# A change to a kernel

A Trainium2 kernel in raw Bass. Each change is traced through the code before it is run; then its result is given, and at the end why.

## The kernel

This version passes the check below. Parts that the changes do not touch are left out, as marked.

~~~python
from contextlib import ExitStack
import concourse.bass as bass
from concourse import mybir
from concourse.alu_op_type import AluOpType as ALU
F32 = mybir.dt.float32
I32 = mybir.dt.int32
ACT = mybir.ActivationFunctionType
AX_X = mybir.AxisListType.X
DVE_ENGINE = (mybir.EngineType.DVE,)
PE_ENGINE = (mybir.EngineType.PE,)
P = 128
N_NODES = 3125
N_EDGES = 50000
D = 128
D_EDGE = 64
TYPES = 6
EPS = 1e-5
NB = -(-N_NODES // P)
NPAD = NB * P
SORT_GROUPS = 7
SORT_BODY = 4 * SORT_GROUPS
EC = -(-N_EDGES // P // SORT_BODY) * SORT_BODY
SORT_ITERS = EC // SORT_BODY
EPAD = EC * P
NCH = -(-(N_EDGES + NB * (P - 1)) // P // 32) * 32
NS = NCH * P
BODY = 16
HALF = BODY // 2
BACK_BODY = 2 * BODY
BACK_PAIRS = BACK_BODY // 2
QUADS = BACK_BODY // 4
BACK_ITERS = NCH // BACK_BODY
PAIRS = BODY // 2
ITERS = NCH // BODY
LASTI = ITERS - 1
NCHX = NCH + BODY
FIELDS = 4
START = BODY
EW = 2 * D
REC = EW + FIELDS
HB = D + 2
ACCW = D + TYPES
ARENA = 36800
GROUPS = -(-NB // 4)
assert NCH % BODY == 0 and NCH % BACK_BODY == 0 and NCH // 4 <= P
assert NCH * P >= N_EDGES + NB * (P - 1) - (P - 1)
WEIGHTS = [("w1l", D), ("w1r", D), ("w2l", D), ("w2r", D), ("nw1", D), ("nw2", D), ("aw1", D), ("aw2", D),
           ("ewa", D), ("ewb", D), ("ew2t", D), ("w3", D), ("m0w1", 3 * D), ("m0w2", D), ("m1w1", 3 * D), ("m1w2", D),
           ("wl", TYPES * D), ("wr", TYPES * D), ("nb1", 1), ("nb2", 1), ("ab1", 1), ("ab2", 1), ("eb1", 1),
           ("eb2", 1)]
ROWS = [("b1", D), ("b2", D), ("ab2", D), ("b3", D), ("m0b1", D), ("m1b1", D), ("lb", 2 * TYPES * D),
        ("m0b2", D), ("m1b2", D), ("gamma", D), ("beta", D)]
def columns(parts):
    at, out = 0, {}
    for name, n in parts:
        out[name] = (at, at + n)
        at += n
    return out, at
W_AT, W_COLS = columns(WEIGHTS)
R_AT, R_COLS = columns(ROWS)
SPREAD = ["m0b2", "m1b2", "gamma", "beta"]
def gnn_kernel(nc, src, dst, etype, x, ea, wpack, rows, out):
    ctx = ExitStack()
    with ctx:
        def sb(name, shape, dt=F32):
            return ctx.enter_context(nc.sbuf_tensor(name, shape, dt))
        def sem(name):
            return ctx.enter_context(nc.semaphore(name))
        rec_dram = nc.dram_tensor("records", (NS + EPAD - N_EDGES, REC), F32).ap()
        hb_dram = nc.dram_tensor("backward_messages", (2 * NS, HB), F32).ap()
        h1_dram = nc.dram_tensor("table_h1", (NPAD, D), F32).ap()
        uw_dram = [nc.dram_tensor(f"table_uw{m}", (NPAD, 2 * D), F32).ap() for m in range(2)]
        y_dram = nc.dram_tensor("table_y", (NPAD * TYPES, D), F32).ap()
        x3_dram = nc.dram_tensor("table_x3", (NPAD, D), F32).ap()
        blk_dram = nc.dram_tensor("chunk_blocks", (2, NCH), I32).ap()
        rec_by_lane = rec_dram[0:NS, :].rearrange("(p c) r -> p c r", p=P)
        hb_by_lane = hb_dram[0:NS, :].rearrange("(p c) r -> p (c r)", p=P)
        w_sb = sb("weights", [P, W_COLS])
        r_sb = sb("bias_rows", [1, R_COLS])
        spread = sb("bias_spread", [P, len(SPREAD), D])
        def W(name, lo=0, n=None):
            a, b = W_AT[name]
            return w_sb[:, a + lo:(a + lo + n if n else b)]
        def R(name):
            a, b = R_AT[name]
            return r_sb[0:1, a:b]
        iota128 = sb("iota128", [P, P])
# ... lines 88 to 91 left out
        iota_t = sb("iota_types", [P, TYPES])
        chunk_no = sb("chunk_no", [P, 4])
        eps_col = sb("eps_col", [P, 1])
        we2 = sb("edge_to_hidden", [P, EW])
        wca = sb("node_to_table", [P, 2, 2, D])
        c_row = sb("hidden_bias_rows", [1, 2, D])
        wrs = sb("wr_sum", [P, D])
        l2_row = sb("l2_bias_row", [1, D])
        start = sb("first_chunks", [P, 2, NB])
        blkrow = sb("block_of_chunk", [1, 2, NCH], I32)
        dloc = sb("dst_local", [P, NCHX])
        sloc = sb("src_local", [P, NCHX])
        cw = sb("edge_weight", [P, NCHX])
        srcidx = sb("src_rows", [P, NCHX], I32)
        yidx = sb("y_rows", [P, NCHX], I32)
        posidx = sb("back_slots", [P, NCHX], I32)
        types1h = sb("types_onehot", [P, NCHX, TYPES])
        invdeg = sb("inv_degree", [P, NB])
        indeg = sb("in_degree", [P, NB])
        icnt = sb("inv_type_count", [P, NB, TYPES])
        srow = sb("sort_index_ring", [P, SORT_BODY], I32)
        gring = sb("gather_index_ring", [P, BODY], I32)
        pring = sb("scatter_index_ring", [P, BODY], I32)
        lane_row = sb("blank_slot_rows", [P, NCH])
        small = sb("small", [P, 8, NB])
        ints = sb("small_ints", [P, 2, NB], I32)
        arena = sb("arena", [P, ARENA])
        top = [0]
        def take(n):
            top[0] += n
            assert top[0] <= ARENA
            return arena[:, top[0] - n:top[0]]
        key_i = take(2 * EC).bitcast(I32).rearrange("p (k e) -> p k e", k=2)
        type_i = take(EC).bitcast(I32)
        tmp_i = take(2 * EC).bitcast(I32).rearrange("p (k e) -> p k e", k=2)
        fld = take(4 * EC).rearrange("p (k e) -> p k e", k=4)
        tmp_f = take(3 * EC).rearrange("p (k e) -> p k e", k=3)
        rec_row = take(EC).bitcast(I32)
        pad_row = take(EC)
# ... lines 131 to 136 left out
        rec_blank = take(REC)
        hb_blank = take(HB)
# ... lines 139 to 149 left out
        back_sq = gathered[:, 8 * 2 * P:16 * 2 * P].rearrange("p (n f) -> p n f", n=8)
        acc_odd = table[:, 0:NB * HB].rearrange("p (b f) -> p b f", b=NB)
        y_ring = table[:, 0:8 * TYPES * D].rearrange("p (n f) -> p n f", n=8)
        onehot = take(4 * 2 * P).rearrange("p (n k f) -> p n k f", n=4, k=2)
        ot_sb = take(4 * 2 * P).rearrange("p (n f) -> p n f", n=4)
        pre = take(2 * 2 * (2 * D + 2)).rearrange("p (n k f) -> p n k f", n=2, k=2)
        hf_sb = take(2 * 2 * D).rearrange("p (n k f) -> p n k f", n=2, k=2)
        hb_sb = take(PAIRS * 2 * HB).rearrange("p (n k f) -> p n k f", n=PAIRS, k=2)
        e_sb = take(2 * HALF * D).rearrange("p (h c f) -> p h c f", h=2, f=D)
        hb_in = arena[:, top[0] - (PAIRS * 2 * HB + 2 * HALF * D):][:, 0:QUADS * 4 * HB]\
            .rearrange("p (q c r) -> p q c r", q=QUADS, r=HB)
        take(max(QUADS * 4 * HB - (PAIRS * 2 * HB + 2 * HALF * D), 0))
        c6 = take(2 * TYPES).rearrange("p (k t) -> p k t", k=2)
        def flat(node):
            return node.rearrange("p b f -> p (b f)")
        banks = [ctx.enter_context(nc.psum_tensor(f"bank{i}", [P, 512], F32)) for i in range(8)]
        tr_ps, pre_ps, sum_ps, back_ps = banks[0:2], banks[2:6], banks[6:8], banks[2:6]
        keys_in = sem("keys_in")
        x_in = sem("x_in")
        w_in = sem("w_in")
        consts = sem("consts")
        const_links = sem("const_links")
        blanks = sem("blanks")
        blanks_out = sem("blanks_out")
        hb_blanks_out = sem("hb_blanks_out")
        rank_tot = sem("rank_tot")
        rank_sum = sem("rank_sum")
        map_ready = sem("map_ready")
        map_out = sem("map_out")
        map_in = sem("map_in")
        ranked = sem("ranked")
        ea_in = [sem(f"ea_in{g}") for g in range(SORT_GROUPS)]
        ea_turned = sem("ea_turned")
        ea_turned_out = sem("ea_turned_out")
        e_hid = sem("e_hid")
# ... lines 185 to 201 left out
            def __init__(self, groups, taker):
                self.groups, self.mm, self.out = groups, stage_mm, stage_out[taker]
                self.mm0, self.out0 = counted["mm"], counted[taker]
                counted["mm"] += groups
                counted[taker] += groups
                self.end = self.out0 + groups
        TABLE_GROUPS = -(-NB // 2)
        S = {name: Stage(groups, taker) for name, groups, taker in [
# ... lines 210 to 220 left out
        def blocks_of(g):
            return range(4 * g, min(4 * g + 4, NB))
        def width(g):
            return P * len(blocks_of(g))
        def span(t, g):
            return flat(t)[:, 512 * g:512 * g + width(g)]
        gathered_into = [sem(f"gathered_into{n}") for n in range(PAIRS)]
        sent_from = [sem(f"sent_from{n}") for n in range(PAIRS)]
        PER_PASS = 32 * ITERS
        rec_out = [[sent_from[g]] for g in range(SORT_GROUPS - 1)] + [sent_from[SORT_GROUPS - 1:SORT_GROUPS + 1]]
        assert SORT_GROUPS + 1 == PAIRS
        def per_body(g):
            return 16 * 4 // len(rec_out[g])
        class Linear:
            def __init__(self, name, number, rows_dram, index, counts=False, weighted=False, stored=0):
                self.gathered0 = number * PER_PASS
                self.rows, self.index, self.counts, self.weighted = rows_dram, index, counts, weighted
                self.stored = stored
                self.width = ACCW if counts else D
                self.idx_ready = sem(name + "_index_ready")
                self.gathered = gathered_into
                self.onehot = sem(name + "_onehot")
                self.mm = sem(name + "_mm")
                self.added = sem(name + "_added")
# ... lines 245 to 267 left out
        HOT_BY = {"act": range(0, BACK_PAIRS, 2), "pool": range(1, BACK_PAIRS, 4), "dve": range(3, BACK_PAIRS, 4)}
        def hot_count(who, i, n):
            return i * len(HOT_BY[who]) + (HOT_BY[who].index(n) + 1)
# ... lines 271 to 274 left out
        pass_d = Linear("d", 5, x3_dram, srcidx, stored=96)
        acc_clear = {p: sem(f"clear{k}") for k, p in enumerate([pass_a, pass_b, *layers, pass_c, pass_d])}
        norm_centred, norm_squared = sem("norm_centred"), sem("norm_squared")
        norm_var, norm_std = sem("norm_var"), sem("norm_std")
# ... lines 279 to 285 left out
        def _(sp):
            sp.dma_start(key_i[:, 0, :], src).then_inc(keys_in, 16)
            sp.dma_start(key_i[:, 1, :], dst).then_inc(keys_in, 16)
            sp.dma_start(type_i, etype).then_inc(keys_in, 16)
            sp.dma_start(w_sb[:, :], wpack).then_inc(w_in, 16)
            sp.dma_start(r_sb[:, :], rows).then_inc(w_in, 16)
            for k, name in enumerate(SPREAD):
                a, b = R_AT[name]
                sp.dma_start(spread[:, k, :], rows[0:1, a:b].to_broadcast([P, D])).then_inc(w_in, 16)
            sp.wait_ge(blanks, 3)
            sp.dma_start(rec_by_lane, rec_blank.unsqueeze(1).to_broadcast([P, NCH, REC])).then_inc(blanks_out, 16)
            def load_features(g, col):
                sp.dma_start(ea_sb[:, g, :],
                             ea.rearrange("(p e) f -> p (e f)", p=P)[:, bass.ds(col, 4 * D_EDGE)])\
                    .then_inc(ea_in[g], 16)
            for g in range(SORT_GROUPS):
                load_features(g, g * 4 * D_EDGE)
            sp.dma_start(hb_by_lane.rearrange("p (c r) -> p c r", r=HB),
                         hb_blank.unsqueeze(1).to_broadcast([P, NCH, HB])).then_inc(hb_blanks_out, 16)
            with sp.Fori(0, SORT_ITERS - 1) as i:
                for g in range(SORT_GROUPS):
                    sp.wait_ge(ea_turned, i * SORT_GROUPS + (g + 1))
                    load_features(g, (i + 1) * (SORT_BODY * D_EDGE) + g * 4 * D_EDGE)
            sp.wait_ge(map_ready, 2)
            for k in range(2):
                sp.dma_start(blk_dram[k].rearrange("(q c) -> q c", c=4),
                             ints[0:NCH // 4, k, 0:4]).then_inc(map_out, 16)
            sp.wait_ge(map_out, 32)
            sp.dma_start(blkrow[0:1, :, :], blk_dram.rearrange("(a k) c -> a k c", a=1)).then_inc(map_in, 16)
            for g in range(SORT_GROUPS):
                for sent in rec_out[g]:
                    sp.wait_ge(sent, per_body(g) * SORT_ITERS)
            for k in range(4):
                part = slice(k * NCH // 4, (k + 1) * NCH // 4)
                sp.dma_start(meta[:, part, :], rec_by_lane[:, part, EW:REC]).then_inc(meta_in, 16)
            sp.wait_ge(sort_done, 1)
            sp.wait_ge(hb_blanks_out, 16)
            sp.dma_start(nA, x.rearrange("(b p) f -> p b f", p=P)).then_inc(x_in, 16)
            sp.wait_ge(S["h1"].out, S["h1"].end)
            sp.dma_start(h1_dram.rearrange("(b p) f -> p b f", p=P), nD).then_inc(tables, 16)
            for L in layers:
                sp.wait_ge(S[f"uw{L.m}"].out, S[f"uw{L.m}"].end)
                table_v = uw_dram[L.m].rearrange("(b p) f -> p b f", p=P)
                sp.dma_start(table_v[:, :, 0:D], lt[:, :, D:2 * D]).then_inc(tables, 16)
                sp.dma_start(table_v[:, :, D:2 * D], lt[:, :, 0:D]).then_inc(tables, 16)
                def load_half(h, chunk):
                    sp.dma_start(e_sb[:, h, :, :], rec_by_lane[:, bass.ds(chunk, HALF), L.m * D:(L.m + 1) * D])\
                        .then_inc(L.loaded[h], 16)
                for h in range(2):
                    load_half(h, h * HALF)
                with sp.Fori(0, LASTI) as i:
                    for h in range(2):
                        sp.wait_ge(L.half, i * PAIRS + (4 * h + 4))
# ... lines 339 to 341 left out
                def load_quad(q, col):
                    sp.dma_start(hb_in[:, q, :, :].rearrange("p c r -> p (c r)"),
                                 hb_by_lane[:, bass.ds(col, 4 * HB)]).then_inc(L.b_in[q], 16)
                for q in range(QUADS):
                    load_quad(q, q * 4 * HB)
                with sp.Fori(0, BACK_ITERS - 1) as i:
                    for q in range(QUADS):
                        sp.wait_ge(L.b_mm, START + i * BACK_PAIRS + (2 * q + 2))
# ... lines 350 to 363 left out
        def _(pool):
            pool.memset(ones[:, :], 1.0).then_inc(const_links, 1)
            pool.memset(ident[:, :], 0.0).then_inc(const_links, 1)
            pool.memset(rec_blank, 0.0).then_inc(const_links, 1)
            pool.memset(hb_blank, 0.0).then_inc(const_links, 1)
            pool.memset(eps_col[:, :], EPS).then_inc(consts, 1)
            pool.iota(iota128[:, :], [[1, P]], base=0, channel_multiplier=0,
# ... lines 371 to 377 left out
            pool.iota(pad_row, [[1, EC]], base=0, channel_multiplier=EC,
                      allow_small_or_imprecise_dtypes=True).then_inc(consts, 1)
            pool.iota(lane_row[:, :], [[1, NCH]], base=NS, channel_multiplier=NCH,
                      allow_small_or_imprecise_dtypes=True).then_inc(lane_rows, 1)
            pool.wait_ge(const_links, 4)
            pool.memset(rec_blank[:, EW + 1:EW + 2], -1.0).then_inc(blanks, 1)
            pool.memset(hb_blank[:, D:D + 1], -1.0).then_inc(blanks, 1)
            pool.affine_select(out=ident[:, :], in_=ident[:, :], compare_op=ALU.not_equal, fill=1.0,
                               base=0, pattern=[[-1, P]], channel_multiplier=1).then_inc(consts, 1)
            pool.affine_select(out=tri[:, :], in_=ones[:, :], compare_op=ALU.is_ge, fill=0.0,
                               base=-1, pattern=[[1, P]], channel_multiplier=-1).then_inc(consts, 1)
            pool.memset(small[:, 7, :], 1.0).then_inc(blanks, 1)
            def passed():
                pool.sem_inc(waits_passed, 1)
            for counter in counters:
                pool.sem_inc(counter, START)
            pool.wait_ge(blanks_out, 16)
            with pool.Fori(0, SORT_ITERS) as i:
                for g in range(SORT_GROUPS):
                    pool.wait_ge(rec_ready, START + i * SORT_GROUPS + (g + 1))
                    passed()
                    for e in range(4 * g, 4 * g + 4):
                        pool.indirect_dma_start(
                            out=rec_dram, out_offset=bass.IndirectOffsetOnAxis(ap=srow[:, e:e + 1], axis=0),
                            in_=staging[:, e, :], in_offset=None).then_inc(rec_out[g][e % len(rec_out[g])], 16)
            def gather(p, rows, n, wide):
                for k in range(2):
                    pool.indirect_dma_start(
                        out=gat_sb[:, n, k, 0:wide], out_offset=None, in_=rows,
                        in_offset=bass.IndirectOffsetOnAxis(ap=gring[:, 2 * n + k:2 * n + k + 1], axis=0))\
                        .then_inc(p.gathered[n], 16)
            def linear(p):
                if p.stored:
                    pool.wait_ge(tables, p.stored)
                def body(i, prev):
                    for n in range(PAIRS):
                        if n % 4 == 0:
                            pool.wait_ge(p.idx_ready, i * 2 + (n // 4 + 1))
                            passed()
                        if prev is not None:
                            pool.wait_ge(p.mm, START + prev * PAIRS + (n + 1))
                            passed()
                        gather(p, p.rows, n, D)
# ... lines 421 to 424 left out
                def send(n, i):
                    if n % 4 == 0:
                        pool.wait_ge(L.pos_ready, i * 2 + (n // 4 + 1))
                        passed()
                    pool.wait_ge(L.relu, START + i * PAIRS + (n + 1))
                    passed()
                    for k in range(2):
                        pool.indirect_dma_start(
                            out=hb_dram,
                            out_offset=bass.IndirectOffsetOnAxis(ap=pring[:, 2 * n + k:2 * n + k + 1], axis=0),
                            in_=hb_sb[:, n, k, :], in_offset=None).then_inc(L.sent[n], 16)
# ... lines 436 to 454 left out
            def onehots_by_source(L):
                pool.wait_ge(L.mm, START + NCH // 2)
                pool.wait_ge(L.onehot, NCH // 2 + 2)
                with pool.Fori(0, BACK_ITERS) as i:
                    for n in HOT_BY["pool"]:
                        pool.wait_ge(L.b_in[n // 2], i * 16 + 16)
                        pool.wait_ge(L.b_mm, START + i * BACK_PAIRS + (n - 7))
                        passed()
                        for k in range(2):
                            last = pool.tensor_scalar(back_hot[:, n % 8, k, :], iota128[:, :],
                                                      hb_in[:, n // 2, 2 * (n % 2) + k, D:D + 1], None, ALU.is_equal)
                        last.then_inc(L.b_onehot["pool"], 1)
# ... lines 467 to 476 left out
        def _(act):
            def evacuate(name, dst_t, func=ACT.Copy, bias=None):
                st = S[name]
                for g in range(GROUPS):
                    act.wait_ge(st.mm, st.mm0 + g + 1)
                    src_ps = banks[g % 4][:, 0:width(g)]
                    if bias is None:
                        act.activation(span(dst_t, g), src_ps, func).then_inc(st.out, 1)
                    else:
                        act.activation(span(dst_t, g), src_ps, func, bias=bias).then_inc(st.out, 1)
            def onehots_by_source(L):
                mine = HOT_BY["act"]
                def scratch(at, k):
                    return back_sq[:, at, k * P:(k + 1) * P]
                def squares(i, at):
                    n = mine[at]
                    act.wait_ge(L.b_onehot["act"], START + i * len(mine) + (at - 3))
                    act.wait_ge(L.b_in[n // 2], i * 16 + 16)
                    for k in range(2):
                        last = act.activation(scratch(at, k), iota128[:, :], ACT.Square,
                                              scale=-1.0, bias=hb_in[:, n // 2, 2 * (n % 2) + k, D:D + 1])
                    last.then_inc(L.b_squares, 1)
                def relu_of(i, at):
                    n = mine[at]
                    act.wait_ge(L.b_squares, i * len(mine) + (at + 1))
                    act.wait_ge(L.b_mm, START + i * BACK_PAIRS + (n - 7))
                    act.activation(back_hot[:, n % 8, :, :].rearrange("p k f -> p (k f)"), back_sq[:, at, :],
                                   ACT.Relu, scale=-1.0, bias=ones[:, 0:1]).then_inc(L.b_onehot["act"], 1)
# ... lines 505 to 513 left out
            def norm(k):
                act.wait_ge(norm_centred, k + 1)
                act.activation(flat(nE), flat(nD), ACT.Square).then_inc(norm_squared, 1)
                act.wait_ge(norm_var, k + 1)
                act.activation(small[:, 2, :], small[:, 1, :], ACT.Sqrt, bias=eps_col[:, 0:1],
                               scale=1.0 / D).then_inc(norm_std, 1)
# ... lines 520 to 527 left out
            def features_out(i, g):
                act.wait_ge(ea_turned, i * SORT_GROUPS + (g + 1))
                act.wait_ge(e_hid, START + i * SORT_GROUPS + max(g - 1, 0))
                act.activation(ea_t[:, g % 2, :], banks[g % 2][:, 0:2 * P], ACT.Copy).then_inc(ea_turned_out, 1)
            def hidden_out(i, g):
                act.wait_ge(e_hid, START + i * SORT_GROUPS + (g + 1))
                act.wait_ge(e_mm, START + i * SORT_GROUPS + max(g - 1, 0))
                act.activation(hid_sb[:, g % 2, :], banks[2 + g % 2][:, :], ACT.Relu, bias=W("eb1"))\
                    .then_inc(e_hid_out, 1)
# ... lines 537 to 557 left out
                def turned_out(n, count):
                    act.wait_ge(L.turned, count + 1)
                    act.activation(ot_sb[:, n % 4, :], tr_ps[n % 2][:, 0:2 * P], ACT.Copy)\
                        .then_inc(L.turned_out, 1)
                def relu(i, n):
                    act.wait_ge(L.summed, START + i * PAIRS + (n + 1))
                    act.wait_ge(L.mm, START + i * PAIRS + (n - 1))
                    act.wait_ge(L.sent[n], i * 32 + L.sent0[n])
                    act.activation(hf_sb[:, n % 2, :, :], pre[:, n % 2, :, 0:D], ACT.Relu)
                    act.activation(hb_sb[:, n, :, :], pre[:, n % 2, :, D:2 * D + 2], ACT.Relu)\
                        .then_inc(L.relu, 1)
# ... lines 569 to 584 left out
            for b in range(NB):
                if b >= 8:
                    act.wait_ge(y_out[b % 8], 16 * (b // 8))
                for h, (lo, hi) in enumerate(((0, 4 * D), (4 * D, TYPES * D))):
                    act.wait_ge(st.mm, st.mm0 + 2 * b + h + 1)
                    act.activation(y_ring[:, b % 8, lo:hi], banks[(2 * b + h) % 4][:, 0:hi - lo], ACT.Copy)\
# ... lines 591 to 598 left out
        def _(dve):
            links = [0]
            def link(ins):
                links[0] += 1
                ins.then_inc(chain, 1)
                dve.wait_ge(chain, links[0])
            dve.wait_ge(consts, 8)
            dve.wait_ge(blanks, 3)
            dve.wait_ge(keys_in, 48)
            link(dve.tensor_scalar(tmp_f[:, 0, :], pad_row, float(N_EDGES), None, ALU.is_ge))
            link(dve.tensor_scalar(pad_row, pad_row, float(NS - N_EDGES), None, ALU.add))
            link(dve.tensor_tensor(pad_row, pad_row, tmp_f[:, 0, :], ALU.mult))
            link(dve.tensor_copy(fld[:, 0, :], key_i[:, 0, :]))
            link(dve.tensor_copy(fld[:, 2, :], type_i))
            link(dve.tensor_scalar(tmp_i[:, 0, :], key_i[:, 1, :], P - 1, None, ALU.bitwise_and))
            link(dve.tensor_copy(fld[:, 1, :], tmp_i[:, 0, :]))
            for key in range(2):
                link(dve.tensor_scalar(tmp_i[:, 0, :], key_i[:, key, :], 7, None, ALU.arith_shift_right))
                link(dve.tensor_copy(tmp_f[:, 0, :], tmp_i[:, 0, :]))
                shape = [P, NB, EC]
                hot = onehot_b[:, :, 1:EC + 1]
                link(dve.tensor_tensor(hot, tmp_f[:, 0, :].unsqueeze(1).to_broadcast(shape),
                                       iota_b[:, :].unsqueeze(2).to_broadcast(shape), ALU.is_equal))
                totals, nch, first, ends = (small[:, k, :] for k in range(4))
                dve.tensor_reduce(totals, hot, AX_X, ALU.add).then_inc(rank_tot, 1)
                dve.wait_ge(rank_sum, key + 1)
                before, whole = banks[0][:, 0:NB], banks[0][:, 64:64 + NB]
                link(dve.tensor_scalar(nch, whole, float(P - 1), None, ALU.add))
                link(dve.tensor_copy(ints[:, 0, :], nch))
                link(dve.tensor_scalar(ints[:, 1, :], ints[:, 0, :], 7, None, ALU.arith_shift_right))
                link(dve.tensor_copy(nch, ints[:, 1, :]))
                link(dve.tensor_tensor_scan(first, small[:, 7, :], nch, 0.0, ALU.mult, ALU.add))
                link(dve.tensor_tensor(start[:, key, :], first, nch, ALU.subtract))
                link(dve.scalar_tensor_tensor(out=first, in0=start[:, key, :], scalar=float(P), in1=before,
                                              op0=ALU.mult, op1=ALU.add))
                link(dve.tensor_tensor(ends, first, totals, ALU.add))
                link(dve.tensor_scalar(onehot_b[:, 0, 0:1], first[:, 0:1], -1.0, None, ALU.add))
                link(dve.tensor_tensor(onehot_b[:, 1:NB, 0], first[:, 1:NB], ends[:, 0:NB - 1], ALU.subtract))
                line = [P, NB * (EC + 1)]
                link(dve.tensor_tensor_scan(running.rearrange("p b e -> p (b e)"),
                                            ones[:, 0:1].to_broadcast(line),
                                            onehot_b.rearrange("p b e -> p (b e)"), 0.0, ALU.mult, ALU.add))
                link(dve.tensor_tensor(running[:, :, 1:EC + 1], running[:, :, 1:EC + 1], hot, ALU.mult))
                link(dve.tensor_reduce(tmp_f[:, 0, :], running[:, :, 1:EC + 1].rearrange("p b e -> p e b"),
                                       AX_X, ALU.add))
                link(dve.tensor_copy(tmp_i[:, 0, :], tmp_f[:, 0, :]))
                link(dve.tensor_scalar(tmp_i[:, 1, :], tmp_i[:, 0, :], P - 1, None, ALU.bitwise_and))
                link(dve.tensor_copy(tmp_f[:, 1, :], tmp_i[:, 1, :]))
                link(dve.tensor_scalar(tmp_i[:, 1, :], tmp_i[:, 0, :], 7, None, ALU.arith_shift_right))
                link(dve.tensor_copy(tmp_f[:, 2, :], tmp_i[:, 1, :]))
                link(dve.scalar_tensor_tensor(out=tmp_f[:, 0, :], in0=tmp_f[:, 1, :], scalar=float(NCH),
                                              in1=tmp_f[:, 2, :], op0=ALU.mult, op1=ALU.add))
                if key == 0:
                    link(dve.tensor_copy(fld[:, 3, :], tmp_f[:, 0, :]))
                else:
                    link(dve.tensor_tensor(tmp_f[:, 0, :], tmp_f[:, 0, :], pad_row, ALU.add))
                    dve.tensor_copy(rec_row, tmp_f[:, 0, :]).then_inc(ranked, 1)
                    dve.wait_ge(ranked, 1)
            def make_records(i, prev):
                for g in range(SORT_GROUPS):
                    if prev is not None:
                        for sent in rec_out[g]:
                            dve.wait_ge(sent, prev * per_body(g) + per_body(g))
                    dve.tensor_copy(srow[:, 4 * g:4 * g + 4], rec_row[:, bass.ds(i * SORT_BODY + 4 * g, 4)])
                    dve.tensor_copy(staging[:, 4 * g:4 * g + 4, EW:REC].rearrange("p e r -> p r e"),
                                    fld[:, :, bass.ds(i * SORT_BODY + 4 * g, 4)])
                    dve.wait_ge(e_mm, START + i * SORT_GROUPS + (g + 1))
                    for k in range(2):
                        last = dve.tensor_copy(staging[:, 4 * g + k:4 * g + 4:2, 0:EW],
                                               banks[4 + 2 * (g % 2) + k][:, :].rearrange("p (e f) -> p e f", e=2))
                    last.then_inc(rec_ready, 1)
            make_records(0, None)
            with dve.Fori(0, SORT_ITERS - 1) as j:
                make_records(j + 1, j)
            shape = [P, 4, NB - 1]
            cmp = running.rearrange("p b e -> p (b e)")[:, 0:4 * (NB - 1)].rearrange("p (c b) -> p c b", c=4)
            for key in range(2):
                link(dve.tensor_tensor(cmp, start[:, key, 1:NB].unsqueeze(1).to_broadcast(shape),
                                       chunk_no[:, :].unsqueeze(2).to_broadcast(shape), ALU.is_le))
                link(dve.tensor_reduce(small[:, 0, 0:4], cmp, AX_X, ALU.add))
                dve.tensor_copy(ints[:, key, 0:4], small[:, 0, 0:4]).then_inc(map_ready, 1)
            dve.tensor_reduce(wrs[:, :], W("wr").rearrange("p (t f) -> p f t", t=TYPES), AX_X, ALU.add)
            dve.tensor_reduce(l2_row[0:1, :], R("lb").rearrange("p (t f) -> p f t", t=2 * TYPES), AX_X, ALU.add)
# ... lines 682 to 710 left out
            def clear(p):
                dve.memset(acc, 0.0).then_inc(acc_clear[p], 1)
                dve.wait_ge(acc_clear[p], 1)
            def list_half(ring, index, h, col, done):
                dve.tensor_copy(ring[:, h * HALF:(h + 1) * HALF], index[:, bass.ds(col, HALF)]).then_inc(done, 1)
            def add_chunk(p_added, count, blk, part, ps):
                dve.wait_ge(p_added, START + count)
                slot = acc[:, bass.ds(blk, 1), 0:part].rearrange("p a f -> p (a f)")
                dve.tensor_tensor(slot, slot, ps, ALU.add).then_inc(p_added, 1)
            def add_pair(p_added, count, blk0, blk1, part, ps0, ps1):
                for k, (sums, blk, ps) in enumerate(((acc, blk0, ps0), (acc_odd, blk1, ps1))):
                    dve.wait_ge(p_added, START + count + (k - 1))
                    slot = sums[:, bass.ds(blk, 1), 0:part].rearrange("p a f -> p (a f)")
                    dve.tensor_tensor(slot, slot, ps, ALU.add).then_inc(p_added, 1)
            def block_numbers(which, i):
                return nc.values_load_multi_w_load_instructions(
                    blkrow[0:1, which, bass.ds(i * BODY, BODY)], engines=DVE_ENGINE, min_val=0, max_val=NB - 1,
                    skip_runtime_bounds_check_because="a chunk's block is a count of at most NB - 1 blocks")[1]
            def linear(p):
                def hot(i, n):
                    for k in range(2):
                        col = i * BODY + (2 * n + k)
                        last = dve.tensor_scalar(onehot[:, n % 4, k, :], iota128[:, :], dloc[:, bass.ds(col, 1)],
                                                 cw[:, bass.ds(col, 1)] if p.weighted else None, ALU.is_equal,
                                                 *([ALU.mult] if p.weighted else []))
                    last.then_inc(p.onehot, 1)
                def add(i, n, blks):
                    dve.wait_ge(p.mm, START + i * PAIRS + (n + 1))
                    for k in range(2):
                        add_chunk(p.added, i * BODY + (2 * n + k), blks[2 * n + k], p.width,
                                  sum_ps[n % 2][:, k * 256:k * 256 + p.width])
# ... lines 742 to 756 left out
            def message(L):
                def hot(i, n):
                    for k in range(2):
                        last = dve.tensor_scalar(onehot[:, n % 4, k, :], iota128[:, :],
                                                 dloc[:, bass.ds(i * BODY + (2 * n + k), 1)], None, ALU.is_equal)
                    last.then_inc(L.onehot, 1)
                def half_total(i, n):
                    if n % 4 == 0:
                        dve.wait_ge(L.loaded[n // 4], i * 16 + 16)
                    dve.wait_ge(L.gathered[n], i * 32 + (L.gathered0 + 32))
                    dve.wait_ge(L.relu, START + i * PAIRS + (n - 1))
                    dve.tensor_copy(pre[:, n % 2, :, 2 * D], sloc[:, bass.ds(i * BODY + 2 * n, 2)])
                    c = 2 * (n % 4)
                    dve.tensor_tensor(pre[:, n % 2, :, 0:2 * D].rearrange("p k (d f) -> p k d f", d=2),
                                      gat_sb[:, n, :, :].rearrange("p k (d f) -> p k d f", d=2),
                                      e_sb[:, n // 4, c:c + 2, :].unsqueeze(2).to_broadcast([P, 2, 2, D]),
                                      ALU.add).then_inc(L.half, 1)
                def total(i, n):
                    dve.wait_ge(L.half, i * PAIRS + (n + 1))
                    dve.wait_ge(L.pre, i * PAIRS + (n + 1))
                    dve.tensor_tensor(pre[:, n % 2, :, 0:2 * D], pre[:, n % 2, :, 0:2 * D],
                                      pre_ps[n % 4][:, :].rearrange("p (k f) -> p k f", k=2),
                                      ALU.add).then_inc(L.summed, 1)
                def add(i, n, blks):
                    dve.wait_ge(L.mm, START + i * PAIRS + (n + 1))
                    if L.m == 0:
                        dve.wait_ge(L.c6, START + i * BODY + 2 * n)
                        dve.tensor_tensor(c6, sum_ps[n % 2][:, 256:256 + 2 * TYPES].rearrange("p (k t) -> p k t", k=2),
                                          types1h[:, bass.ds(i * BODY + 2 * n, 2), :], ALU.mult).then_inc(L.c6, 1)
                    for k in range(2):
                        add_chunk(L.added, i * BODY + (2 * n + k), blks[2 * n + k], D,
                                  sum_ps[n % 2][:, k * D:(k + 1) * D])
                    if L.m == 0:
                        dve.wait_ge(L.c6, START + i * BODY + (2 * n + 1))
                        dve.tensor_reduce(cw[:, bass.ds(i * BODY + 2 * n, 2)], c6, AX_X, ALU.add).then_inc(L.c6, 1)
                for n in range(2):
                    dve.memset(pre[:, n, :, 2 * D + 1], 1.0)
# ... lines 794 to 821 left out
                def hot(i, n):
                    dve.wait_ge(L.b_in[n // 2], i * 16 + 16)
                    c = 2 * (n % 2)
                    dve.tensor_tensor(back_hot[:, n % 8, :, :], iota128[:, :].unsqueeze(1).to_broadcast([P, 2, P]),
                                      hb_in[:, n // 2, c:c + 2, D:D + 1].to_broadcast([P, 2, P]),
                                      ALU.is_equal).then_inc(L.b_onehot["dve"], 1)
                def add(i, n, blks):
                    dve.wait_ge(L.b_mm, START + i * BACK_PAIRS + (n + 1))
                    add_pair(L.b_added, i * BACK_BODY + 2 * n, blks[2 * (n % PAIRS)], blks[2 * (n % PAIRS) + 1], HB,
                             back_ps[n % 4][:, 0:HB], back_ps[n % 4][:, 256:256 + HB])
# ... lines 832 to 843 left out
            def norm(k, to):
                link(dve.tensor_reduce(small[:, 0, :], nD, AX_X, ALU.add))
                link(dve.tensor_scalar(small[:, 0, :], small[:, 0, :], 1.0 / D, None, ALU.mult))
                dve.tensor_tensor(nD, nD, small[:, 0, :].unsqueeze(2).to_broadcast([P, NB, D]), ALU.subtract)\
                    .then_inc(norm_centred, 1)
                dve.wait_ge(norm_squared, k + 1)
                dve.tensor_reduce(small[:, 1, :], nE, AX_X, ALU.add).then_inc(norm_var, 1)
                dve.wait_ge(norm_std, k + 1)
                link(dve.reciprocal(small[:, 3, :], small[:, 2, :]))
                return dve.tensor_tensor(to, nD, small[:, 3, :].unsqueeze(2).to_broadcast([P, NB, D]), ALU.mult)
            def take_out(name, dst_t, add_t):
                st = S[name]
                for g in range(GROUPS):
                    dve.wait_ge(st.mm, st.mm0 + g + 1)
                    dve.tensor_tensor(span(dst_t, g), banks[g % 4][:, 0:width(g)], span(add_t, g), ALU.add)\
                        .then_inc(st.out, 1)
                dve.wait_ge(st.out, st.end)
            def over_features(t):
                return t.unsqueeze(2).to_broadcast([P, NB, D])
# ... lines 863 to 877 left out
            for L in layers:
# ... lines 879 to 882 left out
                dve.tensor_tensor(nE, ident[:, :].unsqueeze(1).to_broadcast([P, NB, D]),
                                  over_features(small[:, 4, :]), ALU.mult).then_inc(ready[f"accT{L.m}"], 1)
                take_out(f"new{L.m}", nC, nD)
                if L.m == 0:
# ... lines 887 to 892 left out
            link(norm(2, nD))
            link(dve.tensor_tensor(nD, nD, spread[:, 2, :].unsqueeze(1).to_broadcast([P, NB, D]), ALU.mult))
            link(dve.tensor_tensor(nD, nD, spread[:, 3, :].unsqueeze(1).to_broadcast([P, NB, D]), ALU.add))
            link(dve.scalar_tensor_tensor(out=nD, in0=nD, scalar=0.0, in1=nA, op0=ALU.max, op1=ALU.add))
            norm(3, nA).then_inc(ready["hT"], 1)
            linear(pass_d)
# ... lines 899 to 903 left out
        def _(pe):
            pe.wait_ge(consts, 8)
            pe.wait_ge(w_in, 16 * (2 + len(SPREAD)))
            for m in range(2):
                w1b = W(f"m{m}w1", D, D)
                pe.matmul(banks[1][:, m * D:(m + 1) * D], W("ew2t"), w1b, start=True, stop=True)
                row = banks[1][0:1, 256 + m * D:256 + (m + 1) * D]
                pe.matmul(row, W("eb2"), w1b, start=True, stop=False)
                last = pe.matmul(row, ones[0:1, 0:1], R(f"m{m}b1"), start=False, stop=True)
            last.then_inc(fold_mm, 1)
            for key in range(2):
                pe.wait_ge(rank_tot, key + 1)
                pe.matmul(banks[0][:, 0:NB], tri[:, :], small[:, 0, :], start=True, stop=True)
                pe.matmul(banks[0][:, 64:64 + NB], ones[:, :], small[:, 0, :], start=True, stop=True)\
                    .then_inc(rank_sum, 1)
            pe.wait_ge(ranked, 1)
            pe.wait_ge(folded, 1)
            def features(i, g):
                pe.wait_ge(ea_in[g], i * 16 + 16)
                pe.wait_ge(ea_turned_out, START + i * SORT_GROUPS + max(g - 1, 0))
                for k in range(2):
                    last = pe.transpose(banks[g % 2][:, k * P:(k + 1) * P],
                                        ea_sb[:, g, k * 2 * D_EDGE:(k + 1) * 2 * D_EDGE], ident[:, :])
                last.then_inc(ea_turned, 1)
            def hidden(i, g):
                pe.wait_ge(ea_turned_out, START + i * SORT_GROUPS + (g + 1))
                pe.wait_ge(e_hid_out, START + i * SORT_GROUPS + max(g - 1, 0))
                pe.matmul(banks[2 + g % 2][:, 0:2 * P], W("ewa"), ea_t[:, g % 2, :], start=True, stop=True)
                pe.matmul(banks[2 + g % 2][:, 2 * P:4 * P], W("ewb"), ea_t[:, g % 2, :], start=True, stop=True)\
                    .then_inc(e_hid, 1)
            def own_part(i, g):
                pe.wait_ge(e_hid_out, START + i * SORT_GROUPS + (g + 1))
                pe.wait_ge(rec_ready, START + i * SORT_GROUPS + max(g - 1, 0))
                for k in range(2):
                    for j in range(2):
                        last = pe.matmul(banks[4 + 2 * (g % 2) + k][:, j * EW:(j + 1) * EW],
                                         hid_sb[:, g % 2, (2 * k + j) * P:(2 * k + j + 1) * P], we2[:, :],
                                         start=True, stop=True)
                last.then_inc(e_mm, 1)
            def sort_body(i, prev):
                for g in range(SORT_GROUPS):
                    features(i, g)
                    if g:
                        own_part(i, g - 1)
                    elif prev is not None:
                        own_part(prev, SORT_GROUPS - 1)
                    hidden(i, g)
# ... lines 951 to 954 left out
            def groups(name, emit):
                st = S[name]
                before = list(S).index(name) - 1
                if before >= 0:
                    last_stage = list(S.values())[before]
                    pe.wait_ge(last_stage.out, last_stage.end)
                for g in range(st.groups):
                    if g >= 4:
                        pe.wait_ge(st.out, st.out0 + g - 3)
                    emit(g, banks[g % 4]).then_inc(st.mm, 1)
            def turn(name, src_t):
                def emit(g, bank):
                    for j, b in enumerate(blocks_of(g)):
                        last = pe.transpose(bank[:, j * P:(j + 1) * P], src_t[:, b, 0:D], ident[:, :])
                    return last
                groups(name, emit)
            def product(name, weight, in_t):
                groups(name, lambda g, bank: pe.matmul(bank[:, 0:width(g)], weight, span(in_t, g),
                                                       start=True, stop=True))
            def node_rows(name, parts, bias):
                def emit(g, bank):
                    for j, b in enumerate(blocks_of(g)):
                        o = bank[:, j * P:(j + 1) * P]
                        pe.matmul(o, ones[0:1, :], bias, start=True, stop=False)
                        for k, (in_t, weight) in enumerate(parts):
                            last = pe.matmul(o, in_t[:, b, :], weight, start=False, stop=k == len(parts) - 1)
                    return last
                groups(name, emit)
            def block_numbers(which, i):
                return nc.values_load_multi_w_load_instructions(
                    blkrow[0:1, which, bass.ds(i * BODY, BODY)], engines=PE_ENGINE, min_val=0, max_val=NB - 1,
                    skip_runtime_bounds_check_because="a chunk's block is a count of at most NB - 1 blocks")[1]
# ... lines 987 to 1001 left out
                def turned(n, count):
                    pe.wait_ge(L.onehot, count + 1)
                    pe.wait_ge(L.turned_out, START + (count - 1))
                    for k in range(2):
                        last = pe.transpose(tr_ps[n % 2][:, k * P:(k + 1) * P], onehot[:, n % 4, k, :], ident[:, :])
                    last.then_inc(L.turned, 1)
                def local_part(i, n, blks):
                    pe.wait_ge(L.turned_out, START + i * PAIRS + (n + 1))
                    pe.wait_ge(L.summed, START + i * PAIRS + (n - 3))
                    for k in range(2):
                        last = pe.matmul(pre_ps[n % 4][:, k * 2 * D:(k + 1) * 2 * D],
                                         ot_sb[:, n % 4, k * P:(k + 1) * P],
                                         lt[:, bass.ds(blks[2 * n + k], 1), :].rearrange("p a f -> p (a f)"),
                                         start=True, stop=True)
                    last.then_inc(L.pre, 1)
# ... lines 1017 to 1039 left out
            def backward(L):
                pe.wait_ge(L.added, START + NCH)
                with pe.Fori(0, BACK_ITERS) as i:
                    for n in range(BACK_PAIRS):
                        who = next(who for who in HOT_BY if n in HOT_BY[who])
                        pe.wait_ge(L.b_onehot[who], START + hot_count(who, i, n))
                        pe.wait_ge(L.b_added, START + i * BACK_BODY + 2 * (n - 3))
                        for k in range(2):
                            last = pe.matmul(back_ps[n % 4][:, k * 256:k * 256 + HB], back_hot[:, n % 8, k, :],
                                             hb_in[:, n // 2, 2 * (n % 2) + k, :], start=True, stop=True)
                        last.then_inc(L.b_mm, 1)
# ... lines 1051 to 1073 left out
                def emit(g, bank):
                    for j in range(min(2, NB - 2 * g)):
                        o = bank[:, j * 2 * D:(j + 1) * 2 * D]
                        pe.matmul(o[:, D:2 * D], ones[0:1, :], c_row[0:1, m, :], start=True, stop=False,
                                  skip_group_check=True)
                        pe.matmul(o[:, D:2 * D], nD[:, 2 * g + j, :], wca[:, m, 1, :], start=False, stop=True,
                                  skip_group_check=True)
                        last = pe.matmul(o[:, 0:D], nD[:, 2 * g + j, :], wca[:, m, 0, :], start=True, stop=True)
                    return last
# ... lines 1083 to 1089 left out
                def emit_new(g, bank):
                    pe.matmul(bank[:, 0:width(g)], W(f"m{m}w2"), span(nB, g), start=True, stop=False)
                    return pe.matmul(bank[:, 0:width(g)], spread[:, m, :], span(nE, g), start=False, stop=True)
# ... lines 1093 to 1104 left out
            def emit_y(g, bank):
                b, h = divmod(g, 2)
                lo, hi = ((0, 4 * D), (4 * D, TYPES * D))[h]
                return pe.matmul(bank[:, 0:hi - lo], nB[:, b, :], W("wl", lo, hi - lo), start=True, stop=True)
# ... lines 1109 to 1117 left out
def kernel(**inputs):
# ... lines 1119 to 1122 left out
    def edge_list(v, fill):
        flat = np.full(EPAD, fill, v.dtype)
        flat[:N_EDGES] = v
        return flat.reshape(P, EC)
# ... lines 1127 to 1157 left out
    args = [nc.dram_tensor(n, v.shape, mybir.dt.from_np(v.dtype), kind="ExternalInput").ap()
            for n, v in arrays.items()]
    args.append(nc.dram_tensor("out_rows", (N_NODES, D), F32, kind="ExternalOutput").ap())
# ... lines 1161 to 1164 left out
~~~

## The check

Each version is built for the chip and then run in the instruction-level simulator with its race detector on. The run must end, and the outputs must be finite and agree with the reference within bounds. A version can fail by a data race, a semaphore race, a deadlock, NaN or inf, wrong values, a read of memory that it has not written, or a refusal by the build. The simulator fills memory that was never written with NaN and refuses most reads of bytes that still belong to an earlier tile.

## Change 1, to the kernel above

~~~diff
--- before.py
+++ after.py
@@ -8,6 +8,7 @@
 AX_X = mybir.AxisListType.X
 DVE_ENGINE = (mybir.EngineType.DVE,)
 PE_ENGINE = (mybir.EngineType.PE,)
+SP_ENGINE = (mybir.EngineType.SP,)
 P = 128
 N_NODES = 3125
 N_EDGES = 50000
@@ -33,6 +34,7 @@
 PAIRS = BODY // 2
 ITERS = NCH // BODY
 LASTI = ITERS - 1
+FULL = -(-N_EDGES // P)
 NCHX = NCH + BODY
 FIELDS = 4
 START = BODY
@@ -75,6 +77,7 @@
         blk_dram = nc.dram_tensor("chunk_blocks", (2, NCH), I32).ap()
         rec_by_lane = rec_dram[0:NS, :].rearrange("(p c) r -> p c r", p=P)
         hb_by_lane = hb_dram[0:NS, :].rearrange("(p c) r -> p (c r)", p=P)
+        hb_chunks = hb_dram[0:NS, :].rearrange("(p c) r -> p c r", p=P)
         w_sb = sb("weights", [P, W_COLS])
         r_sb = sb("bias_rows", [1, R_COLS])
         spread = sb("bias_spread", [P, len(SPREAD), D])
@@ -98,6 +101,7 @@
         wrs = sb("wr_sum", [P, D])
         l2_row = sb("l2_bias_row", [1, D])
         start = sb("first_chunks", [P, 2, NB])
+        last_chunk = sb("last_chunks", [P, 2, NB], I32)
         blkrow = sb("block_of_chunk", [1, 2, NCH], I32)
         dloc = sb("dst_local", [P, NCHX])
         sloc = sb("src_local", [P, NCHX])
@@ -172,6 +176,7 @@
         blanks = sem("blanks")
         blanks_out = sem("blanks_out")
         hb_blanks_out = sem("hb_blanks_out")
+        ends_ready = sem("ends_ready")
         rank_tot = sem("rank_tot")
         rank_sum = sem("rank_sum")
         map_ready = sem("map_ready")
@@ -293,15 +298,27 @@
                 a, b = R_AT[name]
                 sp.dma_start(spread[:, k, :], rows[0:1, a:b].to_broadcast([P, D])).then_inc(w_in, 16)
             sp.wait_ge(blanks, 3)
-            sp.dma_start(rec_by_lane, rec_blank.unsqueeze(1).to_broadcast([P, NCH, REC])).then_inc(blanks_out, 16)
+            sp.dma_start(rec_by_lane[:, FULL:NCH, :], rec_blank.unsqueeze(1).to_broadcast([P, NCH - FULL, REC]))\
+                .then_inc(blanks_out, 16)
+            def blank_last_chunks(chunks, blank, key, done):
+                sp.wait_ge(done, 16)
+                with sp.Fori(0, NB) as b:
+                    chunk = nc.values_load(last_chunk[0:1, key, bass.ds(b, 1)], engines=SP_ENGINE,
+                                           min_val=0, max_val=NCH - 1,
+                                           skip_runtime_bounds_check_because="a chunk's number")
+                    sp.dma_start(chunks[:, bass.ds(chunk, 1), :], blank.unsqueeze(1)).then_inc(done, 16)
             def load_features(g, col):
                 sp.dma_start(ea_sb[:, g, :],
                              ea.rearrange("(p e) f -> p (e f)", p=P)[:, bass.ds(col, 4 * D_EDGE)])\
                     .then_inc(ea_in[g], 16)
             for g in range(SORT_GROUPS):
                 load_features(g, g * 4 * D_EDGE)
-            sp.dma_start(hb_by_lane.rearrange("p (c r) -> p c r", r=HB),
-                         hb_blank.unsqueeze(1).to_broadcast([P, NCH, HB])).then_inc(hb_blanks_out, 16)
+            sp.dma_start(hb_chunks[:, FULL:NCH, :], hb_blank.unsqueeze(1).to_broadcast([P, NCH - FULL, HB]))\
+                .then_inc(hb_blanks_out, 16)
+            sp.wait_ge(ends_ready, 1)
+            blank_last_chunks(rec_by_lane, rec_blank, 1, blanks_out)
+            sp.wait_ge(ends_ready, 2)
+            blank_last_chunks(hb_chunks, hb_blank, 0, hb_blanks_out)
             with sp.Fori(0, SORT_ITERS - 1) as i:
                 for g in range(SORT_GROUPS):
                     sp.wait_ge(ea_turned, i * SORT_GROUPS + (g + 1))
@@ -319,7 +336,7 @@
                 part = slice(k * NCH // 4, (k + 1) * NCH // 4)
                 sp.dma_start(meta[:, part, :], rec_by_lane[:, part, EW:REC]).then_inc(meta_in, 16)
             sp.wait_ge(sort_done, 1)
-            sp.wait_ge(hb_blanks_out, 16)
+            sp.wait_ge(hb_blanks_out, 16 * (NB + 1))
             sp.dma_start(nA, x.rearrange("(b p) f -> p b f", p=P)).then_inc(x_in, 16)
             sp.wait_ge(S["h1"].out, S["h1"].end)
             sp.dma_start(h1_dram.rearrange("(b p) f -> p b f", p=P), nD).then_inc(tables, 16)
@@ -391,7 +408,7 @@
                 pool.sem_inc(waits_passed, 1)
             for counter in counters:
                 pool.sem_inc(counter, START)
-            pool.wait_ge(blanks_out, 16)
+            pool.wait_ge(blanks_out, 16 * (NB + 1))
             with pool.Fori(0, SORT_ITERS) as i:
                 for g in range(SORT_GROUPS):
                     pool.wait_ge(rec_ready, START + i * SORT_GROUPS + (g + 1))
@@ -612,7 +629,7 @@
             link(dve.tensor_copy(fld[:, 2, :], type_i))
             link(dve.tensor_scalar(tmp_i[:, 0, :], key_i[:, 1, :], P - 1, None, ALU.bitwise_and))
             link(dve.tensor_copy(fld[:, 1, :], tmp_i[:, 0, :]))
-            for key in range(2):
+            for turn, key in enumerate((1, 0)):
                 link(dve.tensor_scalar(tmp_i[:, 0, :], key_i[:, key, :], 7, None, ALU.arith_shift_right))
                 link(dve.tensor_copy(tmp_f[:, 0, :], tmp_i[:, 0, :]))
                 shape = [P, NB, EC]
@@ -621,7 +638,7 @@
                                        iota_b[:, :].unsqueeze(2).to_broadcast(shape), ALU.is_equal))
                 totals, nch, first, ends = (small[:, k, :] for k in range(4))
                 dve.tensor_reduce(totals, hot, AX_X, ALU.add).then_inc(rank_tot, 1)
-                dve.wait_ge(rank_sum, key + 1)
+                dve.wait_ge(rank_sum, turn + 1)
                 before, whole = banks[0][:, 0:NB], banks[0][:, 64:64 + NB]
                 link(dve.tensor_scalar(nch, whole, float(P - 1), None, ALU.add))
                 link(dve.tensor_copy(ints[:, 0, :], nch))
@@ -629,6 +646,8 @@
                 link(dve.tensor_copy(nch, ints[:, 1, :]))
                 link(dve.tensor_tensor_scan(first, small[:, 7, :], nch, 0.0, ALU.mult, ALU.add))
                 link(dve.tensor_tensor(start[:, key, :], first, nch, ALU.subtract))
+                link(dve.tensor_scalar(small[:, 5, :], first, -1.0, 0.0, ALU.add, ALU.max))
+                dve.tensor_copy(last_chunk[:, key, :], small[:, 5, :]).then_inc(ends_ready, 1)
                 link(dve.scalar_tensor_tensor(out=first, in0=start[:, key, :], scalar=float(P), in1=before,
                                               op0=ALU.mult, op1=ALU.add))
                 link(dve.tensor_tensor(ends, first, totals, ALU.add))
@@ -649,11 +668,11 @@
                 link(dve.scalar_tensor_tensor(out=tmp_f[:, 0, :], in0=tmp_f[:, 1, :], scalar=float(NCH),
                                               in1=tmp_f[:, 2, :], op0=ALU.mult, op1=ALU.add))
                 if key == 0:
-                    link(dve.tensor_copy(fld[:, 3, :], tmp_f[:, 0, :]))
+                    dve.tensor_copy(fld[:, 3, :], tmp_f[:, 0, :]).then_inc(ranked, 1)
                 else:
                     link(dve.tensor_tensor(tmp_f[:, 0, :], tmp_f[:, 0, :], pad_row, ALU.add))
-                    dve.tensor_copy(rec_row, tmp_f[:, 0, :]).then_inc(ranked, 1)
-                    dve.wait_ge(ranked, 1)
+                    link(dve.tensor_copy(rec_row, tmp_f[:, 0, :]))
+            dve.wait_ge(ranked, 1)
             def make_records(i, prev):
                 for g in range(SORT_GROUPS):
                     if prev is not None:
@@ -911,8 +930,8 @@
                 pe.matmul(row, W("eb2"), w1b, start=True, stop=False)
                 last = pe.matmul(row, ones[0:1, 0:1], R(f"m{m}b1"), start=False, stop=True)
             last.then_inc(fold_mm, 1)
-            for key in range(2):
-                pe.wait_ge(rank_tot, key + 1)
+            for turn in range(2):
+                pe.wait_ge(rank_tot, turn + 1)
                 pe.matmul(banks[0][:, 0:NB], tri[:, :], small[:, 0, :], start=True, stop=True)
                 pe.matmul(banks[0][:, 64:64 + NB], ones[:, :], small[:, 0, :], start=True, stop=True)\
                     .then_inc(rank_sum, 1)
~~~

### Trace

1. The diff, in order.
- `SP_ENGINE` and `FULL = -(-N_EDGES // P)` are added.
- `hb_chunks` is a second view of `hb_dram[0:NS]`.
- `last_chunk` is `[P, 2, NB]` I32 in SBUF, and `ends_ready` is a semaphore.
- SP blanks only chunks `FULL:NCH` of the two DRAM arrays. A loop over NB blocks then blanks one register-addressed chunk per block, counted on `blanks_out` or `hb_blanks_out`.
- The SP and Pool waits on these semaphores rise to `16 * (NB + 1)`.
- DVE ranks key 1 first, then key 0; its `rank_sum` wait counts turns.
- Two DVE instructions write `small[:, 5, :]` and `last_chunk`.
- `ranked` moves to the copy into `fld[:, 3, :]`, and the `rec_row` copy becomes a link.
- PE renames its loop variable.

2. Constants. NB = 25, EC = 392, SORT_ITERS = 14, NCH = 416, NS = 53248, FULL = 391, REC = 260, HB = 130. The static blank covers chunks 391 to 415. The final count is 16 * 26 = 416 on each blank semaphore.

3. Do the blanked chunks cover every slot that the scatter leaves empty? A block with n edges takes (n + 127) >> 7 chunks, and only its last one can be partial. The total is at least ceil(50000 / 128) = 391, so an unused chunk has number 391 or more. Chunks below 391 are full or are some block's last one. For records the rank is split as `P - 1` (lane) and `>> 7` (chunk), and the row is lane * NCH + chunk, which is the `(p c)` view. Real edges fill the full chunks. Destination pads fit the extra rows: a pad matching no block has rank 0, and `pad_row` sends it to NS + 0 through NS + 175, the 176 rows allocated.

4. Is the same true of `hb_dram`? Its slots come from `fld[:, 3, :]`, the key 0 rank, so the last chunks of key 0 apply. Every real edge sends a row there. If source pads counted in a block, they would reserve slots that nobody writes. The fill passed to `edge_list` is among the omitted lines of `kernel`, so this is not decided here. A fill outside the block range, as the destination's row arithmetic requires, leaves no such slot.

5. Is the last chunk computed from the right value? The scan leaves the inclusive chunk total in `first`; `start` is `first - nch`. The new `tensor_scalar(small[:, 5, :], first, -1.0, 0.0, ALU.add, ALU.max)` precedes the `scalar_tensor_tensor` that overwrites `first`. For nch = 16, 16 it yields 15 and 31; block 24 yields the last used chunk. An empty block would repeat its predecessor's chunk, making two unordered writes of one place. The input generator is omitted; 50000 edges over 25 blocks make an empty block unlikely for ordinary random inputs. The argument order matches the weighted `hot` call.

6. Same-engine hazards. The vector-engine page of the Trainium skill says that a read after a write on VectorE needs a semaphore. The `small[:, 5, :]` write is linked before `tensor_copy(last_chunk...)`. That copy is not linked, but its consumer is SP. In turn 1, `small[:, 5, :]` is rewritten after many links on an in-order queue; `last_chunk` uses a different key plane. `totals`, `nch`, `first` and `ends` use planes 0 to 3, and plane 7 holds ones.

7. Is `last_chunk` loaded before it is written, or with the wrong key? The first `ends_ready` increment is from key 1 (destination), and `sp.wait_ge(ends_ready, 1)` precedes `blank_last_chunks(rec_by_lane, rec_blank, 1, ...)`. The second is from key 0, and wait 2 precedes the `hb_chunks` call. Records use destination order and backward rows use source order. Partition 0 is valid because `whole` is the all-ones product.

8. Blank DMA ordering. `wait_ge(done, 16)` holds until the static blank has its full increment, so a last chunk at 391 or above is not written by two DMAs in flight. Trips 0, 12 and 24 bring the issued total to 32, 224 and 416. The DMA page warns that intermediate values of a shared semaphore prove nothing; the only later waits are for all 416. Pool waits 416 before its first record scatter. For `hb_dram`, SP waits 416 before `x_in`, as previously with 16. Different non-empty blocks have different chunks, so the 25 DMAs do not overlap. Their sources are finished by `sp.wait_ge(blanks, 3)`: three Pool increments.

9. Could the earlier SP wait close a cycle? DVE needs consts, blanks, the three key loads and `rank_sum`. Keys and weights are issued before SP waits. PE needs `consts` 8 and `w_in`, and then answers `rank_tot` 1 and 2; no later SP instruction is needed. `consts` and `blanks` come from Pool before its `blanks_out` wait. The seven first feature loads are also issued before the `ends_ready` waits. Afterwards SP enters the reload loop. No cycle is visible.

10. Ranking order. Turn 0 is key 1: `pad_row` is added and `rec_row` is copied with a link. Turn 1 is key 0: the `fld[:, 3, :]` copy raises `ranked` to 1, and DVE waits for it after the loop. PE also waits for `ranked` before transposes reuse `banks[0]`. Is that bank free between turns? PE's second pair waits for `rank_tot` 2, which DVE raises after linked reads of `before` and `whole`. `rank_sum` 1 and 2 match turn + 1, so the swap leaves counts intact.

11. Legality of new operands. `last_chunk[0:1, key, ds(b, 1)]` is a single I32 element. The DMA sides are `[128, 1, 260]` or `[128, 1, 130]`. DRAM is addressed by register and SBUF keeps partitions in dim 0. Values lie in 0 to 415. Each partition is one contiguous run, far below the descriptor limit. The DVE operands are SBUF and start at partition 0.

12. Space. Bytes per partition: weights 16408, rows 11264, spread 2048, `iota128` 512, small constants 44, `we2` to `l2_row` 5120, `start` 200, `blkrow` 3328, six index arrays 10368, `types1h` 10368, degree arrays 800, rings 240, `lane_row` 1664, `small` and `ints` 1000, arena 147200. That is 210564. Lines 88 to 91 are omitted; the names `ident`, `tri`, `ones`, `iota_b` at their likely sizes add about 1636, giving about 212200. Rounding to 32 bytes adds about 216; `last_chunk` adds 224. The result, near 212640, is below about 212,800 by under 200 bytes, with the omitted allocations assumed.

13. Weighing. No printed line shows an unordered access, an unmet count or a wrong key. Remaining doubts are the source pad fill, an empty block and the narrow space margin. The riskiest new access is the register-addressed blank write against the scatters into the same chunks; `pool.wait_ge(blanks_out, 16 * (NB + 1))` closes it for records and `sp.wait_ge(hb_blanks_out, 16 * (NB + 1))` before `x_in` for backward rows. The forecast is a pass.

Verdict before the run: it passes the check (chance of passing: 80 in 100).

### Result

The version passed the check.

## Why change 1 passed

A near version failed with a data race:

~~~text
RaceCondition: Single-core race (core 0)
WRITE(records) without proper synchronization with prior op WRITE(records) that updates blanks_out to 16, but this WRITE only waited on blanks_out >= 0. Both are SDMA packets (numbered per (queue, engine) ring, over the whole run, in the order their producers registered them): prior is packets on HWDGE queue of SP (qSPDynamicHW) engines 0,1,2,3,4,5,6,7,8,9,10,11,12,13,14,15 (#9 on engine 0); current is packets on HWDGE queue of SP (qSPDynamicHW) engines 0,1,2,3,4,5,6,7,8,9,10,11,12,13,14,15 (#41 on engine 0): same ring (engine 0), but no packet from #9 up to (not including) #41 carries DMB or  [cut]
[cut]
~~~

From that version to this one:

~~~diff
--- before.py
+++ after.py
@@ -302,4 +302,5 @@
                 .then_inc(blanks_out, 16)
             def blank_last_chunks(chunks, blank, key, done):
+                sp.wait_ge(done, 16)
                 with sp.Fori(0, NB) as b:
                     chunk = nc.values_load(last_chunk[0:1, key, bass.ds(b, 1)], engines=SP_ENGINE,
~~~

The change could most easily break where two blank writes overlap. The static DMA covers `FULL:NCH`, chunks 391 to 415. The loop writes each block's last chunk, and that can lie in the same range: at least 391 chunks are used, so block 24's last chunk is 390 or higher, and 391 or higher once more than 391 are used.

Both DMAs sit on SP's queue. By the Trainium skill's DMA page, a shared queue or engine does not order them; the first one's full completion increment does. `sp.wait_ge(done, 16)` supplies it. Only the static blank has been issued on `done` then, so 16 has one meaning.

The near version lacks only that line. Its message names a WRITE of `records`, which waited only on `blanks_out >= 0`, against the prior WRITE that brings `blanks_out` to 16. The prior is the static blank, the first DMA issued on `blanks_out`; the current is a loop DMA, the only other write of `records` that the printed code issues from SP. The same helper closes the `hb_chunks` case, for which no message is printed.

Pool's `blanks_out` wait, `16 * (NB + 1)` = 416, covers all 26 blank DMAs before the record scatters. In the near version both writes carry the same blank bytes and precede that wait, so a changed value on a chip is not evident; not run.

The trace in hindsight. The forecast was right. Step 8 decided it: it quotes the wait's purpose, that "a last chunk at 391 or above is not written by two DMAs in flight", which is what the near version fails to ensure. The constants, the 416 total and the 210564-byte sum recount correctly.

Step 4 rested on the left-out fill of `edge_list`, step 5 on left-out inputs, and step 12 on assumed sizes for left-out allocations. The pass settles that the build found space, and that in the simulator neither the source pads nor an empty block spoiled this input. An input with an empty block after block 0 would still have two unordered blank writes of one chunk; not run.

To carry over. When one bulk DMA write is split into a static part and register-addressed parts that can fall in its range, check that the issuing engine waits for the static part's full increment before the first of the others, because sharing a queue does not order them.
